# A change to a kernel

A Trainium2 kernel in raw Bass. Each change is traced through the code before it is run; then its result is given, and at the end why.

## The inputs

From the reference program:

~~~python
kernel_name = 'mk_seq_preln_d1_jaxref_r8_d9fec9'
~~~

The reference program's inputs, by name, type and shape:

~~~text
L0_attn_x: float32 [4, 1024, 128]
L0_attn_w_in: float32 [128, 128]
L0_attn_b_in: float32 [128]
L0_attn_conv_w: float32 [128, 128, 3]
L0_attn_conv_b: float32 [128]
L0_attn_A_log: float32 [128, 16]
L0_attn_D: float32 [128]
L0_attn_w_B: float32 [16, 128]
L0_attn_b_B: float32 [16]
L0_attn_w_C: float32 [16, 128]
L0_attn_b_C: float32 [16]
L0_attn_w_d1: float32 [8, 128]
L0_attn_b_d1: float32 [8]
L0_attn_w_d2: float32 [128, 8]
L0_attn_b_d2: float32 [128]
L0_attn_w_out: float32 [128, 128]
L0_attn_b_out: float32 [128]
L0_ffn_positions: int32 [128]
L0_ffn_theta: float32 [32]
L0_ffn_gamma1: float32 [128]
L0_ffn_gamma2: float32 [128]
L0_ffn_q_w: float32 [128, 1024]
L0_ffn_q_b: float32 [1024]
L0_ffn_k_w: float32 [128, 1024]
L0_ffn_k_b: float32 [1024]
L0_ffn_v_w: float32 [128, 1024]
L0_ffn_v_b: float32 [1024]
L0_ffn_o_w: float32 [1024, 128]
L0_ffn_o_b: float32 [128]
L0_ffn_router_w: float32 [128, 31]
L0_ffn_router_b: float32 [31]
L0_ffn_sh_w1: float32 [128, 128]
L0_ffn_sh_b1: float32 [128]
L0_ffn_sh_w2: float32 [128, 128]
L0_ffn_sh_b2: float32 [128]
L0_ffn_re_w1: float32 [31, 128, 128]
L0_ffn_re_b1: float32 [31, 128]
L0_ffn_re_w2: float32 [31, 128, 128]
L0_ffn_re_b2: float32 [31, 128]
~~~

## The kernel

This version passes the check below. Parts that the changes do not touch are left out, as marked.

~~~python
from contextlib import ExitStack
import numpy as np
import concourse.bass as bass
from concourse import mybir
ALU = mybir.AluOpType
ACT = mybir.ActivationFunctionType
AX_X = mybir.AxisListType.X
F32 = mybir.dt.float32
F32R = mybir.dt.float32r
BF16 = mybir.dt.bfloat16
P = 128
BATCH, SEQ, DM = 4, 1024, 128
TILES = SEQ // P
HALF = 512
HALVES = SEQ // HALF
TPH = HALF // P
STATES = 16
DT_RANK = 8
HEADS, HD = 16, 64
PAIRS = HEADS // 2
EXPERTS = 32
ROUTED = 31
TOP = 3
SLOTS = 4
SPLITS = PAIRS + 1
UNITS = EXPERTS * HALVES
HG_BUFS = 4
DOWN_LAG = 3
EPS = 1e-5
SCALE = HD ** -0.5
MASKED = -1e30
HIGHEST = 3e38
ENGINES = 5
C_B_IN, C_CONV_B, C_B_D1, C_B_D2, C_D, C_THETA, C_SIGN = range(7)
C_ALOG = 7
C_B1 = C_ALOG + STATES
C_QK = C_B1 + EXPERTS
NCOLS = C_QK + 4 * PAIRS
TWO_PI_A = 6.28125
TWO_PI_B = float(np.float32(np.round((2 * np.pi - TWO_PI_A) * 2.0 ** 17) / 2.0 ** 17))
TWO_PI_C = float(np.float32(2 * np.pi - TWO_PI_A - TWO_PI_B))
ROUNDER = float(1.5 * 2 ** 23)
PI_BELOW = 3.1415925
QUARTER = P // 4
UNITS_A = 2 * TILES
GROUPS = 2 * TILES + TILES
def unit(t):
    return t // 2, t % 2
def width(t):
    return P * (t // 2 + 1)
def cuts(t):
    w = width(t)
    return [(k, min(k + HALF, w)) for k in range(0, w, HALF)]
def group_at(t):
    return t if t < TILES else TILES + 2 * (t - TILES)
PT_STEP = (TPH - 1, TILES - 1)
PT_BLOCKS = tuple(PT_STEP[c] * (TPH - 1) + TPH * (c + 1) for c in range(HALVES))
PV_ALL = TPH + TILES
PV_FIRST = (0, TPH)
def pv_place(c, j):
    first = max(j - TPH * c, 0)
    at = PT_STEP[c] * first + j
    return slice(at, PT_STEP[c] * (TPH - 1) + j + 1, PT_STEP[c]), P * first
X_ALL = 14 * PAIRS
X_PAIR = 14
PROLOGUE_BANK = (7, 4, 5, 6)
V_AT = (9, 11)
SPREAD_AT, OUTPUT_AT = (12, 8), (14, 10)
NORM_AT = (0, 1, 2, 4, 6)
SUM_SLOT = 3
HIGH_AT = {5: (0, 0), 6: (0, 1), 9: (1, 0), 10: (1, 1)}
LOW_AT = {7: 0, 8: 1}
def x_at(p, kind, k, first, last):
    base = X_PAIR * p + 8
    if kind == "proj":
        return base + k + (2 if first else 0)
    if kind == "old":
        return base + (k if last else (8, 10)[k])
    if kind == "vals":
        return base + (11 if k else 10 if first else 9)
    return base + k + (2 if last else 12)
def program(nc, ins, out):
    with ExitStack() as ctx:
        def sb(name, shape, dt=F32, where=None):
            return (where or ctx).enter_context(nc.sbuf_tensor(name, shape, dt))
        def sem(name):
            return ctx.enter_context(nc.semaphore(name))
        ident = sb("ident", [P, P])
        row_masks = sb("row_masks", [P, HALF], BF16)
        fold32 = sb("fold32", [96, 32])
        fold = sb("fold", [96, 32], BF16)
        mean_of = sb("mean_of", [P, P])
# ... lines 93 to 170 left out
        row_sums = sb("row_sums", [P, UNITS_A], F32, a_ctx)
        inverse = sb("inverse", [P, UNITS_A], F32, a_ctx)
        inverse_wide = sb("inverse_wide", [P, HALF], F32, a_ctx)
# ... lines 174 to 211 left out
        ps = ctx.enter_context(nc.psum_tensor("ps", [P, 8, HALF], F32))
        def banks(a, n=2):
            return ps[:, a:a + n, :].rearrange("p a n -> p (a n)")
        T_BANK = 4
        CTX_BANK, X_BANK = 6, 7
        passed, part_done, weights_in = sem("passed"), sem("part_done"), sem("weights_in")
# ... lines 218 to 234 left out
        w_pair_high_ready, w_pair_split = sem("w_pair_high_ready"), sem("w_pair_split")
        x_out, x_taken = sem("x_out"), sem("x_taken")
        roped_ready, high_a, high_p = sem("roped_ready"), sem("high_a"), sem("high_p")
        low_p, low_d = sem("low_p"), sem("low_d")
        s_out, s_masked, least_ready, e_done = sem("s_out"), sem("s_masked"), sem("least_ready"), sem("e_done")
        t_out, t_taken = sem("t_out"), sem("t_taken")
        pv_out, inverted, inv_ready, ctx_ready = sem("pv_out"), sem("inverted"), sem("inv_ready"), sem("ctx_ready")
        acc_ready, resid_ready = sem("acc_ready"), sem("resid_ready")
        w12_in = [sem(f"w12_in{i}") for i in range(SLOTS)]
        router_out, aff_asked, aff_ready = sem("router_out"), sem("aff_asked"), sem("aff_ready")
        hid_out, hid_ready, gate_out, hg_ready, down_done = (
            sem("hid_out"), sem("hid_ready"), sem("gate_out"), sem("hg_ready"), sem("down_done"))
        an_split, hg_high_ready, hg_low_ready = sem("an_split"), sem("hg_high_ready"), sem("hg_low_ready")
        w12_high_ready, w12_split = sem("w12_high_ready"), sem("w12_split")
        gates_ready, g3_ready = sem("gates_ready"), sem("g3_ready")
        moe_taken, y_stored = sem("moe_taken"), sem("y_stored")
        DOWN_FREE = HALVES * SLOTS
        CREDITS = [(y_stored, 16), (a_taken, 2), (v_taken, 2), (scanned, 2), (bx_ready, 1),
                   (cs_used, 2), (c_taken, 1), (cs_ready, 2),
                   (e_done, 2), (t_taken, 2), (pv_out, PV_ALL), (inv_ready, 2), (ctx_ready, 1),
                   (high_a, 4), (high_p, 2), (low_p, 2), (low_d, 2), (roped_ready, 2),
                   (hid_ready, 2), (hg_ready, 2), (hg_low_ready, HG_BUFS), (down_done, DOWN_FREE)]
        block = ctx.enter_context(nc.Block())
        class Steps:
            def __init__(self, eng, s, base=0):
                self.eng, self.s, self.base, self.n = eng, s, base, 0
            def did(self, made):
                made.then_inc(self.s, 1)
                self.n += 1
            def wait(self):
                self.eng.wait_ge(self.s, self.base + self.n)
            def link(self, made):
                self.did(made)
                self.wait()
        PARTS, V_ANGLES, V_FIRST, V_STEPS, V_OUTS, A_OUTS, A_STEPS = 3, 14, 23, 118, 6, 20, 7
        GATE_BANK = 6
        def part_end(eng, k):
            eng.sem_inc(passed, 1)
            eng.drain().then_inc(part_done, 1)
            eng.wait_ge(part_done, ENGINES * k)
            eng.sem_inc(passed, 1)
        R_CONV, R_GATED, R_BOTH, R_NEXT, R_NEXT_ALL, R_OUT = range(6)
        RSTDS = 6
        def root_at(b, k):
            return 2 + b * RSTDS + k + 1
        def both(t):
            return t.rearrange("p i d -> p (i d)")
# ... lines 282 to 290 left out
        ALL_IN = 16 * len(loads)
        first_loads = [(cols[:, :], ins["cols"]), (pos[:, :], ins["c_pos"].broadcast_to((P, SEQ)))]
        @block.sync
        def _(sp):
            def load_x(i):
                sp.dma_start(xin[:, :, :], ins["x"][bass.ds(i, 1), :, :].rearrange("o (i p) d -> p (o i) d", p=P)
                             ).then_inc(x_in, 16)
# ... lines 298 to 306 left out
                def load_pair(pair, buf):
                    sp.dma_start(w_pair[buf][:, :, :], ins["w_pairs"][bass.ds(pair, 1), :, :, :].rearrange(
                        "o p s n -> p (o s) n")).then_inc(w_pair_in[buf], 16)
# ... lines 310 to 333 left out
            sp.wait_ge(y_stored, 16 * (BATCH + 1))
        def pool_copy(pool, dst, src):
            return pool.tensor_scalar(dst, src, 1.0, 0.0, ALU.mult, ALU.add)
        P_STEPS = 3
        @block.gpsimd
        def _(pool):
# ... lines 340 to 347 left out
            for i in range(2):
                pool.memset(k_low[i][0][HD:P, :].bitcast(F32), 0.0).then_inc(p_setup, 1)
            pool.wait_ge(p_setup, 3)
            for i in range(2):
                pool.memset(k_low[i][1][0:HD, :].bitcast(F32), 0.0).then_inc(p_setup, 1)
            pool.wait_ge(p_setup, 5)
            part_end(pool, 1)
            def inverse_root(at, n, eps=EPS):
                pool.wait_ge(ms_ready, at)
                pool.sem_inc(passed, 1)
                pool.tensor_scalar(ms[:, 0:n], ms[:, 0:n], eps, None, ALU.add).then_inc(ms_plus, 1)
                pool.wait_ge(ms_plus, at)
                pool.tensor_tensor(rstd[:, 0:n], ms[:, 0:n], neg_half[:, 0:n], ALU.pow).then_inc(rstd_ready, 1)
            inverse_root(1, TILES)
            inverse_root(2, 1)
            with pool.Fori(0, BATCH) as b:
# ... lines 364 to 381 left out
                pool.wait_ge(tok_ready, 3 * b + 2)
                pool.tensor_tensor(acc[:, :, :], xa[:, :, :], o_b_r.unsqueeze(1).broadcast_to((P, TILES, P)),
                                   ALU.add).then_inc(acc_ready, 1)
                def split_pair(s, turn_of, par, used):
                    pool.wait_ge(w_pair_in[par], 16 * (b * (SPLITS // 2 + (1 - par)) + turn_of + 1))
                    if used is not None:
                        pool.wait_ge(x_out, X_ALL * b + used)
                    pool.sem_inc(passed, 1)
                    pool_copy(pool, w_pair_high[par][:, :, :], w_pair[par][:, :, :]).then_inc(w_pair_high_ready, 1)
                    pool.wait_ge(w_pair_high_ready, SPLITS * b + s + 1)
                    pool.tensor_tensor(w_pair_low[par][:, :, :], w_pair[par][:, :, :],
                                       w_pair_high[par][:, :, :].bitcast(F32), ALU.subtract).then_inc(w_pair_split, 1)
                    pool.wait_ge(w_pair_split, SPLITS * b + s + 1)
                def prepare(p, par, x_of):
                    n = b * PAIRS + p
                    for g in range(4):
                        k, c = divmod(g, 2)
                        pool.wait_ge(x_taken, X_ALL * b + x_of(2 * g + 1) + 1)
                        pool.wait_ge(high_a, 4 * n + 2 + 2 * k)
                        pool.wait_ge((low_d, low_p)[k], 2 * n + 2)
                        pool.wait_ge(high_p, 2 * n + 2)
                        pool.tensor_tensor(roped[:, k, c * HALF:(c + 1) * HALF], turned[:, 0, g % 2, :],
                                           turned[:, 1, g % 2, :], ALU.add).then_inc(roped_ready, 1)
                    pool.wait_ge(roped_ready, 4 * n + 4 + 2)
                    for h in range(2):
                        own, other = slice(HD * h, HD * h + HD), slice(HD - HD * h, P - HD * h)
                        pool.sem_inc(passed, 1)
                        pool_copy(pool, k_high[par][h][other, :], roped[own, 1, :]).then_inc(high_p, 1)
                        pool.wait_ge(high_p, 2 * n + h + 1 + 2)
                    for h in range(2):
                        own = slice(HD * h, HD * h + HD)
                        pool.wait_ge(high_a, 4 * n + 2 + h + 1 + 4)
                        pool.tensor_tensor(k_low[par][h][own, :], roped[own, 1, :], k_high[par][h][own, :].bitcast(F32),
                                           ALU.subtract).then_inc(low_p, 1)
                        pool.wait_ge(low_p, 2 * n + h + 1 + 2)
                def input_roots():
                    inverse_root(root_at(b, R_NEXT), TILES)
                    pool.wait_ge(rstd_ready, root_at(b, R_NEXT))
                    inverse_root(root_at(b, R_NEXT_ALL), 1)
                    pool.wait_ge(rstd_ready, root_at(b, R_NEXT_ALL))
                def step(p, par, first):
                    prepare(p + 1, 1 - par, lambda k: x_at(p, "proj", k, first, False))
                split_pair(0, 0, 0, None)
                split_pair(1, 0, 1, None)
                prepare(0, 0, lambda k: k)
                step(0, 0, True)
                split_pair(2, 1, 0, 8)
                pool.sem_inc(passed, 1)
                with pool.Fori(0, PAIRS // 2 - 1) as r:
                    for k in range(2):
                        p = 2 * r + 1 + k
                        step(p, 1 - k, False)
                        split_pair(p + 2, r + 1 + k, 1 - k, x_at(p, "proj", 0, False, False))
                input_roots()
                part_end(pool, PARTS * b + 3)
                inverse_root(root_at(b, R_OUT), TILES)
                pool.wait_ge(ms_ready, root_at(b, R_OUT))
                steps.link(pool.tensor_tensor(both(resid[:, :, :]), both(resid[:, :, :]), both(acc[:, :, :]), ALU.add))
                pool.wait_ge(tok_ready, 3 * b + 4)
                pool.tensor_tensor(both(resid[:, :, :]), both(resid[:, :, :]), both(an[:, :, :]), ALU.add
                                   ).then_inc(resid_ready, 1)
                pool.wait_ge(resid_ready, b + 1)
                pool.sem_inc(passed, 1)
                with pool.Fori(0, EXPERTS // SLOTS) as r:
                    for k in range(SLOTS):
                        e = b * EXPERTS + r * SLOTS + k
                        pool.wait_ge(w12_in[k], 16 * (b * (EXPERTS // SLOTS) + r + 1))
                        pool.wait_ge(down_done, HALVES * (e + 1))
                        pool.sem_inc(passed, 1)
                        pool_copy(pool, w12_high[k][:, :, :], w12[k][:, :, :]).then_inc(w12_high_ready, 1)
                        pool.wait_ge(w12_high_ready, e + 1)
                        pool.tensor_tensor(w12_low[k][:, :, :], w12[k][:, :, :], w12_high[k][:, :, :].bitcast(F32),
# ... lines 454 to 456 left out
        def _(act):
            act.wait_ge(first_in, 16 * len(first_loads))
            act.activation(exp_a[:, :], cols[:, C_ALOG:C_ALOG + STATES], ACT.Exp).then_inc(a_setup, 1)
            act.wait_ge(v_setup, V_ANGLES)
# ... lines 461 to 463 left out
            def input_projection(at, normed):
                act.wait_ge(v_norm, normed)
                for c in range(2):
                    act.wait_ge(a_out, at + c + 1)
                    act.activation(xnT_m[:, c * HALF:(c + 1) * HALF], ps[:, c, :], ACT.Identity, bias=x_shift[:, :],
                                   scale=x_scale[:, :]).then_inc(a_taken, 1)
                for c in range(2):
                    act.wait_ge(a_out, at + 2 + c + 1)
                    act.activation(hpad[:, 1 + c * HALF:1 + (c + 1) * HALF], ps[:, c, :], ACT.Identity,
                                   bias=cols[:, C_B_IN:C_B_IN + 1]).then_inc(a_taken, 1)
            input_projection(0, 1)
            with act.Fori(0, BATCH) as b:
                def take(k, n, dst, func, bias=0.0, scale=1.0):
                    act.wait_ge(a_out, b * A_OUTS + k + 1)
                    act.activation(dst, ps[0:n, k % 2, :], func, bias=bias, scale=scale).then_inc(a_taken, 1)
                def col(c, n=P):
                    return cols[0:n, c:c + 1]
# ... lines 481 to 518 left out
                for c in range(2):
                    take(14 + c, P, xnT[:, c * HALF:(c + 1) * HALF], ACT.Identity)
                act.wait_ge(a_taken, b * A_OUTS + 16 + 2)
                act.activation(xn_high[:, :], xnT[:, :], ACT.Copy).then_inc(xn_high_ready, 1)
                def high(n, par, k, h):
                    own = slice(HD * h, HD * h + HD)
                    act.wait_ge(roped_ready, 4 * n + 2 * k + 2 + 2)
                    act.activation((q_split, k_high)[k][par][h][own, :], roped[own, k, :], ACT.Copy,
                                   scale=(-SCALE, 1.0)[k]).then_inc(high_a, 1)
                def exponentials(n, t):
                    act.wait_ge(least_ready, UNITS_A * n + t + 1)
                    if t in (0, TILES):
                        act.wait_ge(inv_ready, 2 * n + t // TILES + 1)
                    act.activation(probs[:, t % 2, 0:width(t)], banks(2 * (t % 2))[:, 0:width(t)], ACT.Exp,
                                   bias=least[:, t:t + 1], scale=-1.0, accum_out=row_sums[:, t:t + 1]).then_inc(e_done, 1)
                def keep_turned(n, t):
                    i, h = unit(t)
                    c, first = divmod(i, TPH)
                    for k, (k0, k1) in enumerate(cuts(t)):
                        g = group_at(t) + k
                        act.wait_ge(t_out, GROUPS * n + g + 1)
                        act.wait_ge(pv_out, PV_ALL * n + (TPH, PV_ALL)[c])
                        at = PT_STEP[c] * first
                        dst = probsT[c][:, h, at + k0 // P:at + k1 // P, :].rearrange("p j q -> p (j q)")
                        act.activation(dst, ps[:, T_BANK + g % 2, 0:k1 - k0], ACT.Copy).then_inc(t_taken, 1)
                def keep_factors(n, c, x):
                    act.wait_ge(x_out, X_ALL * b + x + 1)
                    act.wait_ge(ctx_ready, 2 * n + c + 1)
                    act.activation(factors[:, :], ps[:, X_BANK, :], ACT.Copy).then_inc(x_taken, 1)
                def step(p, par, first, last):
                    n = b * PAIRS + p
                    for t in range(UNITS_A):
                        exponentials(n, t)
                        if t == SPREAD_AT[1] and not first:
                            keep_factors(n - 1, 1, x_at(p, "old", 0, first, last))
                        if t == SPREAD_AT[0]:
                            keep_factors(n, 0, x_at(p, "own", 0, first, last))
                        if t in HIGH_AT and not last:
                            high(n + 1, 1 - par, *HIGH_AT[t])
                        if t > 0:
                            keep_turned(n, t - 1)
                        elif not first:
                            keep_turned(n - 1, UNITS_A - 1)
# ... lines 562 to 579 left out
                def gelu(e, c):
                    k = HALVES * (b * EXPERTS + e) + c
                    act.wait_ge(hid_out, k + 1)
                    act.wait_ge(hg_ready, k + 1)
                    act.sem_inc(passed, 1)
                    act.activation(hid[:, c, :], ps[:, c, :], ACT.Gelu,
                                   bias=cols[:, bass.ds(C_B1 + e, 1)]).then_inc(hid_ready, 1)
                def high_of_hg(e, buf, c):
                    k = HALVES * (b * EXPERTS + e) + c
                    act.wait_ge(hg_ready, k + 1 + 2)
                    act.wait_ge(down_done, k + 1 + DOWN_FREE - HG_BUFS)
                    act.activation(hg_high[:, buf, :], hg[:, buf, :], ACT.Copy).then_inc(hg_high_ready, 1)
# ... lines 592 to 614 left out
        def _(dve):
            dve.wait_ge(first_in, 16 * len(first_loads))
            su = Steps(dve, v_setup)
            def slink(made):
                su.did(made)
                dve.wait_ge(v_setup, su.n)
# ... lines 621 to 641 left out
            def root(at, made):
                made.then_inc(ms_ready, 1)
                dve.wait_ge(rstd_ready, at)
            def moments(src, n):
                for i in range(n):
                    st.did(dve.bn_stats(stats[:, i, :], src(i)))
                st.wait()
                dve.sem_inc(passed, 1)
                for i in range(n):
                    st.did(dve.bn_aggr(mv[:, i, :], stats[:, i, :]))
                st.wait()
            def mean_squares(at):
                st.link(dve.tensor_tensor(ms[:, :], mv[:, :, 0], mv[:, :, 0], ALU.mult))
                root(at, dve.tensor_tensor(ms[:, :], ms[:, :], mv[:, :, 1], ALU.add))
            def normed(dst, src, last):
                for i in range(TILES):
                    made = dve.tensor_scalar(dst[:, i, :], src(i), mv[:, i, 0:1], rstd[:, i:i + 1],
                                             ALU.subtract, ALU.mult)
                    last(i, made)
            def signal_last(s):
                return lambda i, made: made.then_inc(s, 1) if i == TILES - 1 else None
            def input_norm(phase, i, at, made_before, bank):
                if phase == 0:
# ... lines 665 to 694 left out
            with dve.Fori(0, BATCH) as b:
# ... lines 696 to 703 left out
                dve.tensor_scalar(nmb[:, 0:1], mv[:, 0, 0:1], rstd[:, 0:1], -1.0, ALU.mult, ALU.mult).then_inc(v_norm, 1)
                def three_parts(dst, src, high, rest, mid, last):
                    st.link(dve.tensor_copy(high, src))
                    st.did(dve.tensor_copy(dst[:, :, 0, :], high))
                    st.link(dve.tensor_tensor(rest, src, high, ALU.subtract))
                    st.link(dve.tensor_copy(mid, rest))
                    st.did(dve.tensor_copy(dst[:, :, 1, :], mid))
                    last(dve.tensor_tensor(dst[:, :, 2, :], rest, mid, ALU.subtract))
# ... lines 712 to 714 left out
                three_parts(bc_parts, bc_tok[:, :, :], bc_high[:, :, :], bc_rest[:, :, :], bc_mid[:, :, :],
                            lambda made: made.then_inc(bc_ready, 1))
                dve.wait_ge(a_step, A_STEPS * b + 6)
                st.link(dve.scalar_tensor_tensor(delta[:, :], z[:, :], 0.0, sp_log[:, :], ALU.max, ALU.add))
                dve.tensor_tensor(du[:, :], delta[:, :], h_act[:, :], ALU.mult).then_inc(delta_ready, 1)
                dve.wait_ge(delta_ready, b + 1)
                def drive(n, k):
                    dve.wait_ge(b_bcast, n + 1)
                    dve.wait_ge(scanned, n + 1)
                    dve.tensor_tensor(bx[:, k, :], du[:, :], banks(2), ALU.mult).then_inc(bx_ready, 1)
                def scan(n, k):
                    dve.wait_ge(bx_ready, n + 2)
                    dve.wait_ge(decay_ready, n + 1)
                    dve.wait_ge(cs_ready, n + 1)
                    dve.tensor_tensor_scan(state[:, k, :], banks(0), bx[:, k, :], 0.0, ALU.mult, ALU.add
                                           ).then_inc(scanned, 1)
# ... lines 731 to 744 left out
                root(root_at(b, R_GATED), dve.tensor_copy(ms[:, :], mv[:, :, 1]))
                normed(g_tok, g_ps, lambda i, made: made.then_inc(v_taken, 1) if i % TPH == TPH - 1 else None)
                for c in range(2):
                    dve.wait_ge(v_out, V_OUTS * b + 3 + c)
# ... lines 749 to 762 left out
                dve.tensor_tensor(xn_low[:, :], xnT[:, :], xn_high[:, :].bitcast(F32), ALU.subtract).then_inc(xn_split, 1)
                def turned_of(n, s, x, k, bank):
                    j, c = 2 * (k // 4) + k % 2, k // 2 % 2
                    sl = slice(c * HALF, (c + 1) * HALF)
                    dve.wait_ge(x_out, X_ALL * b + x + 1)
                    dve.wait_ge(roped_ready, 4 * n + k // 2 + 1)
                    dve.scalar_tensor_tensor(turned[:, k % 2, k // 2 % 2, :], ps[:, bank, :],
                                             cols[:, bass.ds(C_QK + 4 * s + j, 1)], (cos_t, sin_t)[k % 2][:, sl],
                                             ALU.add, ALU.mult).then_inc(x_taken, 1)
                def values(s, par, x, c, bank):
                    dve.wait_ge(x_out, X_ALL * b + x + 1)
                    dve.tensor_tensor(
                        vals[par][:, TPH * c:TPH * (c + 1), :, :].rearrange("p i h d -> p i (h d)"),
                        ps[:, bank, :].rearrange("p (i n) -> p i n", i=TPH),
                        v_b[:, bass.ds(P * s, P)].unsqueeze(1).broadcast_to((P, TPH, P)), ALU.add
                        ).then_inc(x_taken, 1)
                def low(n, par, h):
                    own, other = slice(HD * h, HD * h + HD), slice(HD - HD * h, P - HD * h)
                    dve.wait_ge(high_a, 4 * n + h + 1 + 4)
                    dve.scalar_tensor_tensor(q_split[par][h][other, :], roped[own, 0, :], -SCALE,
                                             q_split[par][h][own, :].bitcast(F32), ALU.mult, ALU.subtract
                                             ).then_inc(low_d, 1)
                def smallest(n, t):
                    bank = 2 * (t % 2)
                    dve.wait_ge(s_out, UNITS_A * n + t + 1)
                    if t < TILES:
                        scores = ps[:, bank, 0:width(t)]
                        dve.sem_inc(passed, 1)
                        dve.tensor_tensor_reduce(scores, scores, row_masks[:, HALF - width(t):HALF], 1.0, HIGHEST,
                                                 ALU.add, ALU.min, least[:, t:t + 1]).then_inc(least_ready, 1)
                    else:
                        scores = banks(bank)[:, 0:width(t)]
                        own = scores[:, width(t) - P:width(t)]
                        dve.tensor_tensor(own, own, row_masks[:, HALF - P:HALF], ALU.add).then_inc(s_masked, 1)
                        dve.wait_ge(s_masked, TILES * n + t - TILES + 1)
                        dve.tensor_reduce(least[:, t:t + 1], scores, AX_X, ALU.min).then_inc(least_ready, 1)
                def invert(n, c):
                    dve.wait_ge(e_done, UNITS_A * n + TILES * (c + 1) + 2)
                    own = inverse[:, TILES * c:TILES * (c + 1)]
                    dve.reciprocal(own, row_sums[:, TILES * c:TILES * (c + 1)]).then_inc(inverted, 1)
                    dve.wait_ge(inverted, 2 * n + c + 1)
                    dve.tensor_copy(inverse_wide[:, :].rearrange("p (t d) -> p t d", d=HD),
                                    own.unsqueeze(2).broadcast_to((P, TILES, HD))).then_inc(inv_ready, 1)
                def scale(n, c, x):
                    dve.wait_ge(x_taken, X_ALL * b + x + 1)
                    dve.wait_ge(pv_out, PV_ALL * n + (TPH, PV_ALL)[c] + PV_ALL)
                    dve.tensor_tensor(ctxT[:, :], ps[:, CTX_BANK, :], factors[:, :], ALU.mult).then_inc(ctx_ready, 1)
                def add_output(c, x):
                    dve.wait_ge(x_out, X_ALL * b + x + 1)
                    dve.wait_ge(x_taken, X_ALL * b + x)
                    dve.wait_ge(acc_ready, b + 1)
                    part = both(acc[:, TPH * c:TPH * (c + 1), :])
                    dve.tensor_tensor(part, part, ps[:, X_BANK, :], ALU.add).then_inc(x_taken, 1)
                def step(p, par, first, last):
                    n = b * PAIRS + p
                    def at(kind, k):
                        return x_at(p, kind, k, first, last)
                    for t in range(UNITS_A):
                        if t < 8 and not last:
                            turned_of(n + 1, p + 1, at("proj", t), t, X_BANK)
                        if t == SPREAD_AT[1] + 1 and not first:
                            scale(n - 1, 1, at("old", 0))
                        if t == OUTPUT_AT[1] and not first:
                            add_output(1, at("old", 1))
                        if t in V_AT and not last:
                            values(p + 1, 1 - par, at("vals", V_AT.index(t)), V_AT.index(t), X_BANK)
                        if t == SPREAD_AT[0] + 1:
                            scale(n, 0, at("own", 0))
                        if t == OUTPUT_AT[0]:
                            add_output(0, at("own", 1))
                        if t in LOW_AT and not last:
                            low(n + 1, 1 - par, LOW_AT[t])
                        if t == 1 and not first:
                            invert(n - 1, 1)
                        if t == TILES + 1:
                            invert(n, 0)
                        if last and t in NORM_AT:
                            input_norm(NORM_AT.index(t), b + 1, root_at(b, R_NEXT), 3 * b + 2, 1)
                        if t + 2 < UNITS_A:
                            smallest(n, t + 2)
                        elif not last:
                            smallest(n + 1, t + 2 - UNITS_A)
                for k in range(8):
# ... lines 846 to 859 left out
                add_output(1, X_ALL - 1)
                dve.wait_ge(x_taken, X_ALL * (b + 1))
                part_end(dve, PARTS * b + 3)
                moments(lambda i: acc[:, i, :], TILES)
# ... lines 864 to 875 left out
                dve.tensor_tensor(logits[:, :, 0:ROUTED], logits[:, :, 0:ROUTED],
                                  red[:, 0, :].unsqueeze(2).broadcast_to(wide), ALU.subtract).then_inc(aff_asked, 1)
                dve.wait_ge(aff_ready, b + 1)
                st.link(dve.tensor_reduce(red[:, 1, :], aff[:, :, 0:ROUTED], AX_X, ALU.add))
# ... lines 880 to 900 left out
                three_parts(gates, struck[:, :, :], g_high[:, :, :], g_rest[:, :, :], g_mid[:, :, :],
                            lambda made: made.then_inc(gates_ready, 1))
                assert st.n == V_STEPS, st.n
                def gated(e, buf, c):
                    k = HALVES * (b * EXPERTS + e) + c
                    dve.wait_ge(hid_ready, k + 3)
                    dve.wait_ge(gate_out, k + 1)
                    dve.wait_ge(hg_low_ready, k + 1)
                    dve.tensor_tensor(hg[:, buf, :], hid[:, c, :], ps[:, 2 + c, :], ALU.mult).then_inc(hg_ready, 1)
                def low_of_hg(e, buf, c):
                    k = HALVES * (b * EXPERTS + e) + c
                    dve.wait_ge(hg_high_ready, k + 1)
                    dve.tensor_tensor(hg_low[:, buf, :], hg[:, buf, :], hg_high[:, buf, :].bitcast(F32), ALU.subtract
                                      ).then_inc(hg_low_ready, 1)
# ... lines 915 to 931 left out
        def _(pe):
            part_end(pe, 1)
            def global_sums(i, bank):
                pe.wait_ge(partial_ready, i + 1)
                pe.matmul(ps[:, bank, 0:2], mean_of[:, :], partial[:, :], start=True, stop=True).then_inc(global_sum, 1)
            def turn(src, bank, n=P):
                for i in range(TPH):
                    made = pe.transpose(ps[0:n, bank, i * P:(i + 1) * P], src(i), ident[:, :])
                return made
            def cut(t, c, shift=0):
                return t[:, c * HALF + shift:(c + 1) * HALF + shift]
            def parts_product(o, w_high, w_low, x_high, x_low, first, last):
                pe.matmul(o, w_high, x_high, start=first, stop=False, skip_group_check=True)
                pe.matmul(o, w_high, x_low, start=False, stop=False, skip_group_check=True)
                return pe.matmul(o, w_low, x_high, start=False, stop=last, skip_group_check=True)
            def input_projection(at, made):
                pe.wait_ge(tok_ready, made)
                for c in range(2):
                    pe.wait_ge(a_taken, at + c + 1)
                    turn(lambda i: x0[:, TPH * c + i, :], c).then_inc(a_out, 1)
                pe.wait_ge(a_taken, at + 2 + 2)
                for c in range(2):
                    pe.matmul(ps[:, c, :], w_in[:, :], cut(xnT_m, c), start=True, stop=True).then_inc(a_out, 1)
            global_sums(0, 2)
            input_projection(0, 1)
            with pe.Fori(0, BATCH) as b:
                def a_bank(k):
                    pe.wait_ge(a_taken, b * A_OUTS + k + 1)
                def v_bank(k):
                    pe.wait_ge(v_taken, b * V_OUTS + k + 1)
                def halves(k, n, lhs, rhs, taps=1):
                    for c in range(2):
                        a_bank(k + c)
                        for t in range(taps):
                            made = pe.matmul(ps[0:n, c, :], lhs(t), rhs(c, t), start=(t == 0), stop=(t == taps - 1))
                        made.then_inc(a_out, 1)
# ... lines 968 to 980 left out
                for c in range(2):
                    a_bank(10 + c)
                    turn(lambda i: bc_parts[:, TPH * c + i, :, :].rearrange("p a n -> p (a n)"), c, 96).then_inc(a_out, 1)
                pe.wait_ge(a_taken, b * A_OUTS + 12 + 2)
                pe.sem_inc(passed, 1)
                def broadcast_b(i):
                    pe.wait_ge(bx_ready, b * STATES + i + 1)
                    for c in range(2):
                        made = pe.matmul(ps[:, 2 + c, :], fold[:, bass.ds(i, 1)].broadcast_to((96, P)),
                                         cut(bc3, c), start=True, stop=True)
                    made.then_inc(b_bcast, 1)
                def broadcast_c(i):
                    pe.wait_ge(c_taken, b * STATES + i + 1)
                    for c in range(2):
                        made = pe.matmul(ps[:, 4 + c, :], fold[:, bass.ds(STATES + i, 1)].broadcast_to((96, P)),
                                         cut(bc3, c), start=True, stop=True)
                    made.then_inc(c_bcast, 1)
                def add_state(i, k):
                    pe.wait_ge(cs_ready, b * STATES + i + 3)
                    for c in range(2):
                        made = pe.matmul(ps[:, 6 + c, :], ident[:, :], cut(cs[:, k, :], c), start=False, stop=False,
                                         skip_group_check=True)
                    made.then_inc(cs_used, 1)
# ... lines 1004 to 1020 left out
                for c in range(2):
                    v_bank(c)
                    turn(lambda i: hc[:, (TPH * c + i) * P:(TPH * c + i + 1) * P], 2 + c).then_inc(v_out, 1)
                for c in range(2):
                    pe.wait_ge(v_taken, b * V_OUTS + c + 1 + 2)
                    a_bank(12 + c)
                    turn(lambda i: g_tok[:, TPH * c + i, :], c).then_inc(a_out, 1)
                for c in range(2):
                    pe.wait_ge(a_taken, b * A_OUTS + 12 + c + 1 + 2)
# ... lines 1030 to 1036 left out
                for c in range(2):
                    a_bank(14 + c)
                    turn(lambda i: xa[:, TPH * c + i, :], c).then_inc(a_out, 1)
                pe.wait_ge(xn_split, b + 1)
                def bank_free(x):
                    pe.wait_ge(x_taken, X_ALL * b + x)
                def project(k, par, bank):
                    j, c = 2 * (k // 4) + k % 2, k // 2 % 2
                    parts_product(ps[:, bank, :], w_pair_high[par][:, j, :], w_pair_low[par][:, j, :],
                                  cut(xn_high, c), cut(xn_low, c), True, True).then_inc(x_out, 1)
                def values(s, c, bank):
                    for i in range(TPH):
                        at = TPH * c + i
                        made = pe.matmul(ps[:, bank, i * P:(i + 1) * P], xnT[:, at * P:(at + 1) * P],
                                         v_w[:, bass.ds(P * s, P)], start=True, stop=True)
                    made.then_inc(x_out, 1)
                def scores(n, par, t):
                    i, h = unit(t)
                    if t == 0:
# ... lines 1056 to 1058 left out
                        pe.wait_ge(low_p, 2 * n + 2 + 2)
                    pe.wait_ge(e_done, UNITS_A * n + t + 1)
                    q = q_split[par][h][:, i * P:(i + 1) * P]
                    for k, (k0, k1) in enumerate(cuts(t)):
                        o = ps[:, 2 * (t % 2) + k, 0:k1 - k0]
                        pe.matmul(o, q, k_high[par][h][:, k0:k1], start=True, stop=False)
                        made = pe.matmul(o, q, k_low[par][h][:, k0:k1], start=False, stop=True)
                    made.then_inc(s_out, 1)
                def turn_probs(n, t):
                    pe.wait_ge(e_done, UNITS_A * n + t + 1 + 2)
                    for k, (k0, k1) in enumerate(cuts(t)):
                        g = group_at(t) + k
                        pe.wait_ge(t_taken, GROUPS * n + g + 1)
                        for at in range(k0, k1, P):
                            made = pe.transpose(ps[:, T_BANK + g % 2, at - k0:at - k0 + P], probs[:, t % 2, at:at + P],
                                                ident[:, :])
                        made.then_inc(t_out, 1)
                def weigh_values(n, par, c, js):
                    if 0 in js:
                        pe.wait_ge(t_taken, GROUPS * n + (TILES, GROUPS)[c] + 2)
                        pe.wait_ge(ctx_ready, 2 * n + c + 1)
                    for j in js:
                        place, at = pv_place(c, j)
                        for g in range(2):
                            made = pe.matmul(ps[HD * g:HD * (g + 1), CTX_BANK, at:HALF].rearrange("p (i q) -> p i q", q=P),
                                             vals[par][:, j, g, :], probsT[c][:, g, place, :], start=(j == 0),
                                             stop=(j == TPH * (c + 1) - 1), skip_group_check=True)
                        made.then_inc(pv_out, 1)
                def spread_inverses(n, c):
                    pe.wait_ge(inv_ready, 2 * n + c + 1 + 2)
                    for i in range(TPH):
                        made = pe.transpose(ps[:, X_BANK, i * P:(i + 1) * P], inverse_wide[:, i * P:(i + 1) * P],
                                            ident[:, :])
                    made.then_inc(x_out, 1)
                def output(n, p, c):
                    pe.wait_ge(ctx_ready, 2 * n + c + 1 + 1)
                    for i in range(TPH):
                        made = pe.matmul(ps[:, X_BANK, i * P:(i + 1) * P], ctxT[:, i * P:(i + 1) * P],
                                         o_w[:, bass.ds(p, 1), :].rearrange("p o n -> p (o n)"), start=True, stop=True)
                    made.then_inc(x_out, 1)
                def step(p, par, first, last):
                    n = b * PAIRS + p
                    def at(kind, k):
                        return x_at(p, kind, k, first, last)
                    for t in range(UNITS_A):
                        if t < 8 and not last:
                            if t == 0:
                                pe.wait_ge(w_pair_split, SPLITS * b + p + 2)
                            bank_free(at("proj", t))
                            project(t, 1 - par, X_BANK)
                        if t == SPREAD_AT[1] and not first:
                            bank_free(at("old", 0))
                            spread_inverses(n - 1, 1)
                        if t == OUTPUT_AT[1] and not first:
                            bank_free(at("old", 1))
                            output(n - 1, p - 1, 1)
                        if t in V_AT and not last:
                            bank_free(at("vals", V_AT.index(t)))
                            values(p + 1, V_AT.index(t), X_BANK)
                        if t == SPREAD_AT[0]:
                            bank_free(at("own", 0))
                            spread_inverses(n, 0)
                        if t == OUTPUT_AT[0]:
                            bank_free(at("own", 1))
                            output(n, p, 0)
                        if t in (1, 3, 5, 7) and not first:
                            weigh_values(n - 1, 1 - par, 1, (t - 1, t))
                        if t in (10, 11):
                            weigh_values(n, par, 0, (2 * t - 20, 2 * t - 19))
                        if t > 0:
                            turn_probs(n, t - 1)
                        elif not first:
                            turn_probs(n - 1, UNITS_A - 1)
                        if last and t == SUM_SLOT:
                            global_sums(b + 1, 1)
                        if t + 2 < UNITS_A:
                            scores(n, par, t + 2)
                        elif not last:
                            scores(n + 1, 1 - par, t + 2 - UNITS_A)
                pe.wait_ge(w_pair_split, SPLITS * b + 1)
                for x in range(10):
                    if x >= 4:
                        bank_free(x - 3)
                    if x < 8:
                        project(x, 0, PROLOGUE_BANK[x % 4])
                    else:
                        values(0, x - 8, PROLOGUE_BANK[x % 4])
                for t in range(2):
                    scores(b * PAIRS, 0, t)
                step(0, 0, True, False)
                with pe.Fori(0, PAIRS // 2 - 1) as r:
                    for k in range(2):
# ... lines 1151 to 1161 left out
                for c in range(2):
                    a_bank(16 + c)
                    turn(lambda i: an[:, TPH * c + i, :], c).then_inc(a_out, 1)
                pe.wait_ge(a_taken, b * A_OUTS + 18 + 2)
                for i in range(TILES):
# ... lines 1167 to 1170 left out
                def hidden(e, slot, c):
                    k = HALVES * (b * EXPERTS + e) + c
                    if c == 0:
                        pe.wait_ge(w12_split, b * EXPERTS + e + 1)
                    pe.wait_ge(hid_ready, k + 1)
                    parts_product(ps[:, c, :], w12_high[slot][:, 0, :], w12_low[slot][:, 0, :], cut(an_high, c),
                                  cut(an_low, c), True, True).then_inc(hid_out, 1)
                def gate_row(e, c):
                    k = HALVES * (b * EXPERTS + e) + c
                    pe.wait_ge(hg_ready, k + 1)
                    pe.matmul(ps[:, 2 + c, :], fold[:, bass.ds(e, 1)].broadcast_to((96, P)), cut(g3, c), start=True,
                              stop=True).then_inc(gate_out, 1)
                def up(e, slot, c):
                    hidden(e, slot, c)
                    gate_row(e, c)
                def down(e, slot, c):
                    k = HALVES * (b * EXPERTS + e) + c
                    buf = (HALVES * slot + c) % HG_BUFS
                    pe.wait_ge(hg_low_ready, k + 1 + HG_BUFS)
                    parts_product(ps[:, 4 + c, :], w12_high[slot][:, 1, :], w12_low[slot][:, 1, :], hg_high[:, buf, :],
                                  hg_low[:, buf, :], False, False).then_inc(down_done, 1)
                pe.wait_ge(an_split, b + 1)
                pe.wait_ge(a_taken, b * A_OUTS + 22 + 2)
# ... lines 1194 to 1219 left out
                for c in range(2):
                    pe.wait_ge(moe_taken, 2 * b + c + 1)
                    v_bank(4 + c)
                    turn(lambda i: moeT[:, (TPH * c + i) * P:(TPH * c + i + 1) * P], 2 + c).then_inc(v_out, 1)
                part_end(pe, PARTS * b + 4)
def constants():
    eye = np.eye(P, dtype=np.float32)
    q, k = np.arange(P)[:, None], np.arange(P)[None, :]
    masks = np.stack([np.where(k > q, MASKED, 0.0), np.where(k < q, MASKED, 0.0)], 1).astype(np.float32)
    fold = (np.arange(96)[:, None] % 32 == np.arange(32)[None, :]).astype(np.float32)
    quarters = np.zeros((P, 4, HD), np.float32)
    for g in range(4):
        quarters[QUARTER * g, g, :] = 1.0
    resets = (np.arange(TILES * EXPERTS) % EXPERTS != 0).astype(np.float32)[None]
    return dict(c_ident=eye, c_quarters=quarters, c_masks=masks, c_fold=fold,
                c_pos=np.arange(SEQ, dtype=np.float32)[None], c_resets=resets)
def kernel(**inputs):
# ... lines 1237 to 1245 left out
    cols[:, C_THETA] = np.tile(f["theta"], P // f["theta"].shape[0])
# ... lines 1247 to 1275 left out
    ins = {k[3:]: nc.dram_tensor(k, v.shape, mybir.dt.from_np(v.dtype), kind="ExternalInput").ap()
           for k, v in arrays.items()}
    out = nc.dram_tensor("out_0", (BATCH, SEQ, DM), F32, kind="ExternalOutput").ap()
# ... lines 1279 to 1282 left out
~~~

## The check

Each version is built for the chip and then run in the instruction-level simulator with its race detector on. The run must end, and the outputs must be finite and agree with the reference within bounds. A version can fail by a data race, a semaphore race, a deadlock, NaN or inf, wrong values, a read of memory that it has not written, or a refusal by the build. The simulator fills memory that was never written with NaN and refuses most reads of bytes that still belong to an earlier tile. The race detector takes semaphore waits and drains, with what follows from them, as order. Queue order serves between TensorE's matmuls and transposes, except in the row-tile case below; on another engine it does not order a compute instruction's write after an earlier compute instruction's read, whatever the distance. It also counts as data races, when nothing orders them, two engines on one PSUM bank and 32-partition quadrant, reads included; two matmuls from different row tiles of one tiling mode into one bank and quadrant; and two Pool instructions in which different Q7 cores both read or both write the same 16 partitions, the cores being counted from each operand's start partition. A wait on an engine's compute instruction covers its earlier compute instructions. Most reads of SBUF or PSUM bytes last written under another tensor's name are refused, padding included.

## Change 1, to the kernel above

~~~diff
--- before.py
+++ after.py
@@ -64,20 +64,26 @@
 X_ALL = 14 * PAIRS
 X_PAIR = 14
 PROLOGUE_BANK = (7, 4, 5, 6)
-V_AT = (9, 11)
-SPREAD_AT, OUTPUT_AT = (12, 8), (14, 10)
+V_AT = (9, 10)
+SPREAD_AT, OUTPUT_AT = (12, 8), (14, 11)
+PV_NEW_AT, PV_OLD_AT = (11, 12), (1, 3, 5, 7)
 NORM_AT = (0, 1, 2, 4, 6)
 SUM_SLOT = 3
 HIGH_AT = {5: (0, 0), 6: (0, 1), 9: (1, 0), 10: (1, 1)}
 LOW_AT = {7: 0, 8: 1}
+def parts(n, slots, t):
+    each = n // len(slots)
+    return tuple(range(each * slots.index(t), each * (slots.index(t) + 1)))
+def proj_bank(k):
+    return 3 if k in (1, 3, 5) else 7
 def x_at(p, kind, k, first, last):
     base = X_PAIR * p + 8
     if kind == "proj":
         return base + k + (2 if first else 0)
     if kind == "old":
-        return base + (k if last else (8, 10)[k])
+        return base + (k if last else (8, 11)[k])
     if kind == "vals":
-        return base + (11 if k else 10 if first else 9)
+        return base + k + (10 if first else 9)
     return base + k + (2 if last else 12)
 def program(nc, ins, out):
     with ExitStack() as ctx:
@@ -251,7 +257,7 @@
         DOWN_FREE = HALVES * SLOTS
         CREDITS = [(y_stored, 16), (a_taken, 2), (v_taken, 2), (scanned, 2), (bx_ready, 1),
                    (cs_used, 2), (c_taken, 1), (cs_ready, 2),
-                   (e_done, 2), (t_taken, 2), (pv_out, PV_ALL), (inv_ready, 2), (ctx_ready, 1),
+                   (e_done, 2), (t_taken, 2), (pv_out, PV_ALL), (inverted, 2), (ctx_ready, 1),
                    (high_a, 4), (high_p, 2), (low_p, 2), (low_d, 2), (roped_ready, 2),
                    (hid_ready, 2), (hg_ready, 2), (hg_low_ready, HG_BUFS), (down_done, DOWN_FREE)]
         block = ctx.enter_context(nc.Block())
@@ -392,7 +398,16 @@
                     pool.tensor_tensor(w_pair_low[par][:, :, :], w_pair[par][:, :, :],
                                        w_pair_high[par][:, :, :].bitcast(F32), ALU.subtract).then_inc(w_pair_split, 1)
                     pool.wait_ge(w_pair_split, SPLITS * b + s + 1)
-                def prepare(p, par, x_of):
+                def widen(n, c, read):
+                    pool.wait_ge(inverted, 2 * n + c + 1 + 2)
+                    if read is not None:
+                        pool.wait_ge(x_out, X_ALL * b + read + 1)
+                    pool.sem_inc(passed, 1)
+                    pool_copy(pool, inverse_wide[:, :].rearrange("p (t d) -> p t d", d=HD),
+                              inverse[:, TILES * c:TILES * (c + 1)].unsqueeze(2).broadcast_to((P, TILES, HD))
+                              ).then_inc(inv_ready, 1)
+                    pool.wait_ge(inv_ready, 2 * n + c + 1)
+                def prepare(p, par, x_of, between):
                     n = b * PAIRS + p
                     for g in range(4):
                         k, c = divmod(g, 2)
@@ -402,6 +417,7 @@
                         pool.wait_ge(high_p, 2 * n + 2)
                         pool.tensor_tensor(roped[:, k, c * HALF:(c + 1) * HALF], turned[:, 0, g % 2, :],
                                            turned[:, 1, g % 2, :], ALU.add).then_inc(roped_ready, 1)
+                    between()
                     pool.wait_ge(roped_ready, 4 * n + 4 + 2)
                     for h in range(2):
                         own, other = slice(HD * h, HD * h + HD), slice(HD - HD * h, P - HD * h)
@@ -420,10 +436,14 @@
                     inverse_root(root_at(b, R_NEXT_ALL), 1)
                     pool.wait_ge(rstd_ready, root_at(b, R_NEXT_ALL))
                 def step(p, par, first):
-                    prepare(p + 1, 1 - par, lambda k: x_at(p, "proj", k, first, False))
+                    n = b * PAIRS + p
+                    if not first:
+                        widen(n - 1, 1, x_at(p, "proj", 0, False, False) - 2)
+                    prepare(p + 1, 1 - par, lambda k: x_at(p, "proj", k, first, False),
+                            lambda: widen(n, 0, None if first else x_at(p, "old", 0, False, False)))
                 split_pair(0, 0, 0, None)
                 split_pair(1, 0, 1, None)
-                prepare(0, 0, lambda k: k)
+                prepare(0, 0, lambda k: k, lambda: None)
                 step(0, 0, True)
                 split_pair(2, 1, 0, 8)
                 pool.sem_inc(passed, 1)
@@ -432,7 +452,11 @@
                         p = 2 * r + 1 + k
                         step(p, 1 - k, False)
                         split_pair(p + 2, r + 1 + k, 1 - k, x_at(p, "proj", 0, False, False))
+                n = b * PAIRS + PAIRS - 1
+                widen(n - 1, 1, x_at(PAIRS - 1, "old", 0, False, True) - 2)
                 input_roots()
+                widen(n, 0, x_at(PAIRS - 1, "old", 0, False, True))
+                widen(n, 1, x_at(PAIRS - 1, "own", 0, False, True))
                 part_end(pool, PARTS * b + 3)
                 inverse_root(root_at(b, R_OUT), TILES)
                 pool.wait_ge(ms_ready, root_at(b, R_OUT))
@@ -528,7 +552,7 @@
                 def exponentials(n, t):
                     act.wait_ge(least_ready, UNITS_A * n + t + 1)
                     if t in (0, TILES):
-                        act.wait_ge(inv_ready, 2 * n + t // TILES + 1)
+                        act.wait_ge(inverted, 2 * n + t // TILES + 1)
                     act.activation(probs[:, t % 2, 0:width(t)], banks(2 * (t % 2))[:, 0:width(t)], ACT.Exp,
                                    bias=least[:, t:t + 1], scale=-1.0, accum_out=row_sums[:, t:t + 1]).then_inc(e_done, 1)
                 def keep_turned(n, t):
@@ -798,11 +822,8 @@
                         dve.tensor_reduce(least[:, t:t + 1], scores, AX_X, ALU.min).then_inc(least_ready, 1)
                 def invert(n, c):
                     dve.wait_ge(e_done, UNITS_A * n + TILES * (c + 1) + 2)
-                    own = inverse[:, TILES * c:TILES * (c + 1)]
-                    dve.reciprocal(own, row_sums[:, TILES * c:TILES * (c + 1)]).then_inc(inverted, 1)
-                    dve.wait_ge(inverted, 2 * n + c + 1)
-                    dve.tensor_copy(inverse_wide[:, :].rearrange("p (t d) -> p t d", d=HD),
-                                    own.unsqueeze(2).broadcast_to((P, TILES, HD))).then_inc(inv_ready, 1)
+                    dve.reciprocal(inverse[:, TILES * c:TILES * (c + 1)], row_sums[:, TILES * c:TILES * (c + 1)]
+                                   ).then_inc(inverted, 1)
                 def scale(n, c, x):
                     dve.wait_ge(x_taken, X_ALL * b + x + 1)
                     dve.wait_ge(pv_out, PV_ALL * n + (TPH, PV_ALL)[c] + PV_ALL)
@@ -819,7 +840,7 @@
                         return x_at(p, kind, k, first, last)
                     for t in range(UNITS_A):
                         if t < 8 and not last:
-                            turned_of(n + 1, p + 1, at("proj", t), t, X_BANK)
+                            turned_of(n + 1, p + 1, at("proj", t), t, proj_bank(t))
                         if t == SPREAD_AT[1] + 1 and not first:
                             scale(n - 1, 1, at("old", 0))
                         if t == OUTPUT_AT[1] and not first:
@@ -1085,7 +1106,7 @@
                                              stop=(j == TPH * (c + 1) - 1), skip_group_check=True)
                         made.then_inc(pv_out, 1)
                 def spread_inverses(n, c):
-                    pe.wait_ge(inv_ready, 2 * n + c + 1 + 2)
+                    pe.wait_ge(inv_ready, 2 * n + c + 1)
                     for i in range(TPH):
                         made = pe.transpose(ps[:, X_BANK, i * P:(i + 1) * P], inverse_wide[:, i * P:(i + 1) * P],
                                             ident[:, :])
@@ -1104,8 +1125,8 @@
                         if t < 8 and not last:
                             if t == 0:
                                 pe.wait_ge(w_pair_split, SPLITS * b + p + 2)
-                            bank_free(at("proj", t))
-                            project(t, 1 - par, X_BANK)
+                            bank_free(at("proj", t) - (1 if 0 < t < 7 else 0))
+                            project(t, 1 - par, proj_bank(t))
                         if t == SPREAD_AT[1] and not first:
                             bank_free(at("old", 0))
                             spread_inverses(n - 1, 1)
@@ -1121,10 +1142,10 @@
                         if t == OUTPUT_AT[0]:
                             bank_free(at("own", 1))
                             output(n, p, 0)
-                        if t in (1, 3, 5, 7) and not first:
-                            weigh_values(n - 1, 1 - par, 1, (t - 1, t))
-                        if t in (10, 11):
-                            weigh_values(n, par, 0, (2 * t - 20, 2 * t - 19))
+                        if t in PV_OLD_AT and not first:
+                            weigh_values(n - 1, 1 - par, 1, parts(TILES, PV_OLD_AT, t))
+                        if t in PV_NEW_AT:
+                            weigh_values(n, par, 0, parts(TPH, PV_NEW_AT, t))
                         if t > 0:
                             turn_probs(n, t - 1)
                         elif not first:
~~~

### Trace

1. Hunks, in the diff's order.
- Constants: `V_AT` (9, 10), `OUTPUT_AT` (14, 11), new `PV_NEW_AT`, `PV_OLD_AT`, `parts`, `proj_bank` (bank 3 for k = 1, 3, 5); `x_at` renumbered for "old" and "vals". Touches `x_out`, `x_taken`.
- `CREDITS`: the credit of 2 moves from `inv_ready` to `inverted`.
- Pool: new `widen` copies `inverse` into `inverse_wide`; `prepare` gains `between`; calls in `step` and in the tail.
- ScalarE `exponentials`: waits on `inverted`.
- VectorE `invert`: keeps the reciprocal only; the wait on `inverted` and the copy go.
- VectorE `turned_of`: reads `proj_bank(t)`.
- TensorE `spread_inverses`: `inv_ready` threshold without `+ 2`.
- TensorE `step`: `bank_free` one lower for 0 < t < 7; projections into `proj_bank(t)`; `weigh_values` for c = 0 at slots 11, 12.

2. Does the numbering of `x_out` match TensorE's order? Middle step, offsets from base = 14p + 8: proj 0..7; slot 8 spread old = 8; slots 9, 10 values = 9, 10; slot 11 output old = 11; slot 12 = 12; slot 14 = 13. `x_at` gives (8, 11), k + 9 and k + 12. First step: proj 10..17, values 18, 19, own 20, 21; p = 1 starts at 22. Last step, base 106: old 106, 107, own 108, 109; tail 110, 111; `X_ALL` = 112. VectorE takes in the same order: values at 9, 10, `add_output` at 11. The counts agree.

3. Who else uses bank 3? `scores` writes `2 * (t % 2) + k`; k = 1 needs `width(t)` > 512, so t ≥ 8. Odd units 9, 11, 13, 15 write bank 3, and `exponentials` reads `banks(2)`, banks 2 and 3, for them. `project(1)` of step p sits in slot 1, after `turn_probs(n - 1, 15)` in slot 0, which waits `e_done` ≥ 16(n−1) + 15 + 1 + 2: exp(n−1, 15) has finished. That exp waited on `least_ready`, so VectorE's mask and reduce on bank 3 are covered. For p = 0, b = 0 `part_end` drains stand before; the batch loop has `part_end` as well.
Is the last read of bank 3 ordered before `scores(n, 9)` in slot 7? Slot 7 has `bank_free(at("proj", 7))` unreduced: `x_taken` ≥ base + 7, so `turned_of` 0..6, k = 5 included, is done. Units 1..7 have width at most 512 and stay in bank 2.

4. The lowered `bank_free`. `project(t)` waits `x_taken` ≥ at(t) − 1, meaning index at(t) − 2 is taken. Banks for t = 0..7: 7, 3, 7, 3, 7, 3, 7, 7. For t = 2..6 the previous user of the bank is t − 2, covered. For t = 7 the previous user is t = 6, and the wait is full. For t = 1 step 3 holds. While VectorE reads one bank, TensorE writes the other; the Trainium skill, "PSUM — Partial Sum Buffer", states that collisions are per bank and quadrant. Slot 8 waits base + 8. No bank is shared unordered.

5. Credits. `inverted` = 2 + reciprocals done. exp(n, 0) waits 2n + 1: 2n − 1 reciprocals, through invert(n−1, 0), the last reader of `row_sums[:, 0:8]`. exp(n, 8) waits 2n + 2: through invert(n−1, 1). `widen(n, c)` waits 2n + c + 3: through invert(n, c). For n = 0, c = 0 that is 3. `inv_ready` has no credit and `spread_inverses` waits 2n + c + 1, the count after `widen(n, c)`. Pool issues them in the order (0,0), (0,1), (1,0), …, (7,0), (7,1), 16 per batch.

6. Can `widen` overwrite `inverse_wide` under a transpose? `widen(n−1, 1)` waits `x_out` ≥ (base − 2) + 1; index 14p + 6 is the previous step's own spread: for p = 1 index 20, for p = 2 index 22 + 12 = 34 = 36 − 2. `widen(n, 0)` waits old spread base + 8, plus 1. Tail: 104 = 92 + 12, then 106, then 108. The first `widen` of a batch has `read=None`; the spread at index 110 of the batch before lies behind `part_end(pool, PARTS * b + 3)`. Each write follows the previous reader.

7. Can the reciprocal overwrite `inverse` under Pool's copy? VectorE no longer does the copy itself. invert(n, 0) at slot 9 follows `scale(n - 1, 1)`, which waits `x_taken` ≥ base + 9: `keep_factors` of old spread, which waited on `x_out`, whose transposes waited `inv_ready` ≥ 2n. That covers widen(n−1, 0). invert(n−1, 1) at slot 1 of step p must follow widen(n−2, 1): `scale(n−2, 1)` in step p − 1 covers it by the same chain. For p = 1 the earlier copy is in the previous batch, behind `part_end`. The dropped `dve.wait_ge(inverted, ...)` guarded only the removed copy.

8. Is `widen` legal, and ordered on Pool? Both operands are fp32 SBUF over 128 partitions from partition 0, so each Q7 core keeps its own 16 partitions. The Trainium skill does not say whether Pool refuses a zero step on a first input; `o_b_r...broadcast_to` has its zero step on a middle dim only. This is an open risk. It ends with `pool.wait_ge(inv_ready, 2 * n + c + 1)` before the cross-partition `k_high` copies. The `roped` adds before it start at partition 0 too. `inverse` is written under its name by `invert` first.

9. Deadlock around `between()`? widen(n, 0) needs invert(n, 0), VectorE slot 9, needing exp(n, 7), and `x_out` base + 9, TensorE slot 8, needing widen(n−1, 1), already issued. VectorE before slot 9 needs `roped_ready` and `high_a` for h = 0, 1 (ScalarE slots 5, 6), all from the adds before `between()`. The delayed `k_high`/`k_low` are needed by `scores(n + 1, 0)` at slot 14; ScalarE's `high` waits only on `roped_ready`. widen(n−1, 1) at step start needs invert at VectorE slot 1; `turned_of` k = 0, 1 waits `roped_ready` ≥ 4(n+1) + 1, and 4(n+1) + 2 stands from the previous `prepare`. TensorE slot 0 needs `w_pair_split` ≥ p + 2, given by `split_pair(p + 1)` before this step. Tail: widen(6, 1) needs VectorE slot 1; `input_norm` is partly left out, and a blocking root wait at slot 0 would close a cycle. `root` blocks on `rstd_ready`, and `NORM_AT` starts at 0; whether a phase calls it is not printed.

10. Moved `weigh_values`. `parts(8, (1,3,5,7), t)` gives (t − 1, t); `parts(4, (11,12), t)` gives (0,1), (2,3). At slot 11 `output(n−1, 1)` waits `ctx_ready` ≥ 2n + 1, the same value as `weigh_values(n, 0)`, met by scale at slot 9. `scale(n, 0)` at slot 13 needs `pv_out` from slot 12; spread comes earlier in that slot and `keep_factors` needs only `x_out` and `ctx_ready` ≥ 2n + 1. `keep_turned` for c = 0 of n + 1 waits 12(n+1) + 4 = 12 + 12n + 4, unchanged. `values` c = 1 at slot 10 overwrites `vals[1 - par]`, read in slot 7; its `x_out` wait follows those matmuls, which complete in order per the Trainium skill, "TensorE: Matmul & The Clock Gate".

11. Weighing. No printed line gives a fault. The riskiest new access is `project` into bank 3, closed by `turn_probs(n - 1, 15)`'s `e_done` wait and by the full `bank_free` at slot 7. The residual risks are the tail order against `input_norm` and the broadcast input on Pool. The forecast is a pass.

Verdict before the run: it passes the check (chance of passing: 70 in 100).

### Result

The version passed the check. It also gave the right result on a Trainium2 chip.

## Why change 1 passed

A near version failed with a data race:

~~~text
RaceCondition: Serialization hazard (Pool instruction with Q7 core 4 writing SBUF partitions 64-79 then Pool instruction with Q7 core 0 writing SBUF partitions 64-79): the earlier instruction is Pool instruction #60 and engine Pool is only synchronized with Pool instructions through #59 when the current instruction issues; two Q7 cores both reading, or both writing, the same 16 SBUF partitions at the same time can corrupt data and hang the Pool engine (seen on trn2 hardware). Make the Pool engine wait for the earlier instruction's completion before it issues the current one.
Earlier instruction:
[cut]
~~~

From that version to this one:

~~~diff
--- before.py
+++ after.py
@@ -407,4 +407,5 @@
                               inverse[:, TILES * c:TILES * (c + 1)].unsqueeze(2).broadcast_to((P, TILES, HD))
                               ).then_inc(inv_ready, 1)
+                    pool.wait_ge(inv_ready, 2 * n + c + 1)
                 def prepare(p, par, x_of, between):
                     n = b * PAIRS + p
~~~

The tightest place is Pool's queue inside `prepare`. `between()` puts `widen`'s copy after the last `roped` add and before the `k_high` copies. `widen` writes `inverse_wide` from partition 0, so Q7 core 4 writes partitions 64-79. The copy for h = 0 writes `k_high[par][h][other, :]` with `other` = 64..127. Counted from that operand's start, core 0 writes 64-79.

The rule, as the message states it: two Pool instructions in which different cores write the same 16 partitions need a wait between them. The Trainium skill, "GPSIMD Engine Reference", says that consecutive Pool instructions are no barrier between cores.

In the original kernel `pool.wait_ge(roped_ready, 4 * n + 4 + 2)` covered the instruction directly ahead of the copies. After the change it covers only the adds. `pool.wait_ge(inv_ready, 2 * n + c + 1)` at the end of `widen` covers the inserted copy.

The near version lacks that line. Its message has Pool synchronized through #59 with #60 unordered, and core 4 against core 0 on 64-79. The tensors are cut from the message, but the adds are already covered by the `roped_ready` wait and the one added line newly orders `widen`'s copy, so #60 is that copy; #59 is likely the last add. The near version on a chip: not run.

The trace in hindsight. One sentence is too wide: step 3's "Units 1..7 have width at most 512 and stay in bank 2" holds for the odd units only, since units 2, 4 and 6 use bank 0; none of them reaches bank 3, so its conclusion stands. Step 8 decided it by quoting the `inv_ready` wait ahead of the cross-partition `k_high` copies, but it did not work out the core 4 and core 0 overlap. Step 11 ranked bank 3 as riskiest; the near version failed on Pool.

Step 3's "`part_end` drains stand before" rested on left-out lines: `broadcast_b` and `turn(..., 2 + c)` write bank 3 after `part_end(pe, 1)`. The printed cover for VectorE's reads is `pe.wait_ge(xn_split, b + 1)`. Step 6 relied on an unprinted TensorE `part_end`, step 9 on `input_norm` and `scores`.

The result settles both open doubts: the broadcast input on Pool built and ran correctly on the chip, and the tail did not deadlock.

To carry over. When a Pool instruction is inserted between an existing wait and a Pool instruction whose operand starts at another partition, count the Q7 cores from each operand's start partition. Where different cores both read or both write the same 16 partitions, check that a wait that covers the inserted instruction, or an explicit drain, precedes the next one, even when the tensors differ.
